# A change to a kernel

A Trainium2 kernel in raw Bass. Each change is traced through the code before it is run; then its result is given, and at the end why.

## The inputs

From the reference program:

~~~python
kernel_name = 'mk_sandwich_d2_jaxref_r8_e8e8c6'
~~~

The reference program's inputs, by name, type and shape:

~~~text
L0_attn_x: float32 [4, 512, 256]
L0_attn_W_in: float32 [1156, 256]
L0_attn_conv_w: float32 [640, 4]
L0_attn_conv_b: float32 [640]
L0_attn_A_log: float32 [4]
L0_attn_dt_bias: float32 [4]
L0_attn_D: float32 [4]
L0_attn_W_out: float32 [256, 512]
L0_ffn_W1: float32 [1024, 256]
L0_ffn_W2: float32 [256, 1024]
L0_ffn_W3: float32 [1024, 256]
L1_attn_memory: float32 [256, 128]
L1_attn_Wq: float32 [1024, 256]
L1_attn_Wk: float32 [1024, 128]
L1_attn_Wv: float32 [1024, 128]
L1_attn_Wo: float32 [256, 1024]
L1_attn_log_beta: float32 [8]
L1_attn_g_state: float32 [256]
L1_attn_b_state: float32 [256]
L1_attn_g_mem: float32 [128]
L1_attn_b_mem: float32 [128]
L1_ffn_ln1_w: float32 [256]
L1_ffn_ln2_w: float32 [256]
L1_ffn_kv_d_w: float32 [256, 64]
L1_ffn_q_d_w: float32 [256, 64]
L1_ffn_k_u_w: float32 [64, 128]
L1_ffn_v_u_w: float32 [64, 256]
L1_ffn_q_u_w: float32 [64, 128]
L1_ffn_rope_k_w: float32 [256, 128]
L1_ffn_rope_q_w: float32 [64, 128]
L1_ffn_o_w: float32 [256, 256]
L1_ffn_sh_gate: float32 [256, 128]
L1_ffn_sh_up: float32 [256, 128]
L1_ffn_sh_down: float32 [128, 256]
L1_ffn_r_gate: float32 [7, 256, 128]
L1_ffn_r_up: float32 [7, 256, 128]
L1_ffn_r_down: float32 [7, 128, 256]
L1_ffn_router_w: float32 [256, 7]
L1_ffn_router_b: float32 [7]
~~~

## The kernel

This version passes the check below. Parts that the changes do not touch are left out, as marked.

~~~python
from contextlib import ExitStack
import itertools
import numpy as np
import concourse.bass as bass
from concourse import mybir
F32 = mybir.dt.float32
BF16 = mybir.dt.bfloat16
ALU = mybir.AluOpType
ACT = mybir.ActivationFunctionType
AX = mybir.AxisListType
P = 128
B, S, D = 4, 512, 256
TPB = S // P
TILES = B * TPB
KD = D // P
# ... lines 16 to 19 left out
HID = 1024
HT = HID // P
NHM, NMEM, MD = 8, 256, 128
KN = NMEM // P
STEPS = 3
NHA, HDA, LAT = 16, 16, 64
NG = 4
NEXP, NR, INTER = 8, 7, 128
# ... lines 28 to 30 left out
VEC = {}
# ... lines 32 to 38 left out
def at(i, per, n):
    return i * per + n
# ... lines 41 to 57 left out
def ssm_block(nc, T, dram):
    X, ident, tri, vec, w_in, w_out = (T[n] for n in ("X", "ident", "tri", "vec", "w_in", "w_out"))
    col = lambda name: vec[:, VEC[name][0]:VEC[name][1]]
    sems = []
    with ExitStack() as ctx:
        def sb(name, shape, dt=F32):
            return ctx.enter_context(nc.sbuf_tensor(name, shape, dt))
        def sem(name):
            sems.append(nc.alloc_semaphore(name=name))
            return sems[-1]
        bank = [ctx.enter_context(nc.psum_tensor(f"m_bank{i}", [P, 512], F32)) for i in range(8)]
# ... lines 69 to 152 left out
        def _(dve):
# ... lines 154 to 208 left out
            def chunks(b, more):
# ... lines 210 to 245 left out
                def chunk_stats(t):
                    dve.wait_ge(o_done, at(b, TPB, t + 1))
                    norm_stats(dve, bank[7][:, 0:D], ostats[:], omv[:]).then_inc(omv_ready, 1)
# ... lines 249 to 348 left out
        def _(act):
            act.wait_ge(T["s_small"], 16 * len(LOAD_SMALL))
            act.activation(neg_a[:], col("A_log"), ACT.Exp).then_inc(a_ready, 1)
# ... lines 352 to 372 left out
            def chunks(b, more):
                def chunk_inputs(t):
# ... lines 375 to 378 left out
                    act.activation(xt[:, t % 2, :], bank[2][:], ACT.Copy).then_inc(xt_ready, 1)
# ... lines 380 to 389 left out
                def chunk_columns(t):
# ... lines 391 to 393 left out
                    act.activation(yzT[:], bank[6][:], ACT.Copy).then_inc(yzT_ready, 1)
                chunk_inputs(0)
                chunk_inputs(1)
                for t in range(TPB):
                    act.wait_ge(yv_ready, at(b, TPB, t + 1))
                    act.activation(ysq[:], yv[:], ACT.Square, scale=float(DI) ** -0.5, accum_out=ms[:]).then_inc(ms_ready, 1)
# ... lines 400 to 413 left out
        def _(pe):
# ... lines 415 to 421 left out
            def projections(b, first):
# ... lines 423 to 428 left out
                for j in range(CJ):
                    n = P if j < NH0 else DS
                    c0 = DI + j * P if j < NH0 else 2 * DI + (j - NH0) * DS
# ... lines 432 to 517 left out
def ffn_block(nc, T):
    X, ident, w1, w3, fly, had = (T[n] for n in ("X", "ident", "w1", "w3", "fly", "had"))
    with ExitStack() as ctx:
# ... lines 521 to 524 left out
        bank = [ctx.enter_context(nc.psum_tensor(f"f_bank{i}", [P, 512], F32)) for i in range(8)]
# ... lines 526 to 533 left out
        hidden = sb("f_hidden", [P, HT, S])
# ... lines 535 to 545 left out
        GATE, UP, ROWS, OUT = 0, 2, 4, 6
# ... lines 547 to 603 left out
        def _(act):
# ... lines 605 to 608 left out
            def group(g, final):
                for j in range(HT):
# ... lines 611 to 613 left out
                    act.activation(act_gate[:, j % 2, :], bank[GATE + j % 2][:], ACT.Silu).then_inc(gate_ready, 1)
# ... lines 615 to 617 left out
            for j in range(HT // 2):
                act.wait_ge(had_done, j + 1)
                act.activation(w2h[:, 2 * j:2 * j + 2, :], bank[j][:], ACT.Copy,
                               scale=float(HID) ** -0.5).then_inc(w2h_ready, 1)
# ... lines 622 to 664 left out
def memory_weights_block(nc, T):
    memory, wq, wk, wv, wo, ident, vec, G1, G2, G3 = (T[n] for n in (
        "memory", "wq", "wk", "wv", "wo", "ident", "vec", "G1", "G2", "G3"))
    col = lambda name: vec[:, VEC[name][0]:VEC[name][1]]
    with ExitStack() as ctx:
# ... lines 670 to 673 left out
        bank = [ctx.enter_context(nc.psum_tensor(f"w_bank{i}", [P, 512], F32)) for i in range(8)]
# ... lines 675 to 719 left out
        def _(act):
            act.activation(beta[:], col("log_beta"), ACT.Exp).then_inc(beta_ready, 1)
            act.wait_ge(mnT_in_psum, 1)
            act.activation(mnT[:], bank[0][:, 0:NMEM], ACT.Identity, scale=col("g_mem"),
                           bias=col("b_mem")).then_inc(mnT_ready, 1)
            act.wait_ge(half_beta, 1)
            for j in range(NHM // 2):
                act.wait_ge(kv_done, 2 * j + 1)
                for i in range(2):
                    last = act.activation(KT[:, 2 * j + i, :], bank[2 * j][:, i * NMEM:(i + 1) * NMEM], ACT.Copy,
                                          scale=beta[:, 2 * j + i:2 * j + i + 1])
                last.then_inc(kt_ready, 1)
            for n, (G, h) in enumerate(products):
                if n % 2 == 0:
                    act.wait_ge(g_done, n + 1)
                    act.activation(G[:, h, :, :], bank[n % 8][:], ACT.Copy).then_inc(act_out, 1)
# ... lines 736 to 773 left out
        self.first, self.last = self.step == 0, self.step == STEPS - 1
def memory_block(nc, T):
    X, ident, vec, G1, G2, G3 = (T[n] for n in ("X", "ident", "vec", "G1", "G2", "G3"))
    col = lambda name, k: vec[:, VEC[name][0] + k:VEC[name][0] + k + 1]
    with ExitStack() as ctx:
# ... lines 779 to 782 left out
        bank = ctx.enter_context(nc.psum_tensor("r_bank", [P, 8, 512], F32))
        SC, TB, ROWS, OUT = 0, 4, 6, 7
# ... lines 785 to 842 left out
        def _(dve):
# ... lines 844 to 899 left out
            def out_stats(a):
# ... lines 901 to 903 left out
                norm_stats(dve, bank[:, OUT, 0:D], ostats[:], omv[:]).then_inc(ostats_ready, 1)
# ... lines 905 to 1065 left out
        def _(act):
            def tile_columns(a):
# ... lines 1068 to 1073 left out
                for i in range(KD):
                    last = act.activation(xnT[:, a.tile % 2, i, :], bank[:, ROWS, i * P:(i + 1) * P], ACT.Identity,
                                          scale=col("g_state", i), bias=col("b_state", i))
# ... lines 1077 to 1094 left out
            def newton_root(a, k):
# ... lines 1096 to 1098 left out
                act.activation(root[:, a.lane], s2[:, a.lane], ACT.Sqrt, scale=1.0 / NMEM).then_inc(root_ready[k], 1)
# ... lines 1100 to 1140 left out
        def _(pe):
            def tile_transpose(a):
# ... lines 1143 to 1147 left out
                for i in range(KD):
                    last = pe.transpose(bank[:, ROWS, i * P:(i + 1) * P], xn[:, a.tile % 2, i * P:(i + 1) * P], ident[:])
# ... lines 1150 to 1165 left out
            def transpose(a, *pairs):
                if not a.live:
                    return
                for p in pairs:
                    if a.m * NPAIR + p >= 2:
                        pe.wait_ge(wT_ready, of_unit(a, NPAIR, p - 1))
                    for _ in range(WARM[p]):
                        pe.matmul(bank[:, TB + p % 2, 0:NMEM], ident[:], G1[:, 0, 0, :], start=True, stop=True)
                    pe.wait_ge(dve_weights, of_unit(a, len(DVE_HEADS), sum(h <= 2 * p + 1 for h in DVE_HEADS)))
                    if any(h // 2 == p for h in ACT_HEADS):
                        pe.wait_ge(act_weights, of_unit(a, len(ACT_HEADS), sum(h <= 2 * p + 1 for h in ACT_HEADS)))
                    for i in range(4):
                        h, piece = 2 * p + i // KN, i % KN
                        last = pe.transpose(bank[:, TB + p % 2, i * P:(i + 1) * P], u[a.lane][:, h, piece * P:(piece + 1) * P],
                                            ident[:])
                    last.then_inc(wT_in_psum, 1)
            def output(a, *pairs):
                if not (a.live and a.last):
                    return
                for p in pairs:
# ... lines 1186 to 1188 left out
                    for i in range(4):
                        h, piece = 2 * p + i // KN, i % KN
                        last = pe.matmul(bank[:, OUT, 0:D], wT[:, a.lane, h, piece, :], G3[:, h, piece, :],
                                         start=h == 0 and piece == 0, stop=h == NHM - 1 and piece == KN - 1)
# ... lines 1193 to 1204 left out
def experts_block(nc, T, out):
    X, ident, vec = T["X"], T["ident"], T["vec"]
    kvq_d, k_pe, q_pe, q_rot, rk_pe, rk_rot = (T[n] for n in ("kvq_d", "k_pe", "q_pe", "q_rot", "rk_pe", "rk_rot"))
    cos_t, sin_t, v_u, o_w = (T[n] for n in ("cos_t", "sin_t", "v_u", "o_w"))
    router, before = T["router"], T["before"]
    gate, up, down = T["gate"], T["up"], T["down"]
    col = lambda name, k: vec[:, VEC[name][0] + k:VEC[name][0] + k + 1]
    HA = HDA + 1
    SLOT = 32
    LOOKS = [[(3, 0)], [(2, 0), (0, 3 * P)], [(1, 0)]]
    NL = 4 * len(LOOKS)
    TURNS = [(3, 0), (3, 1), (3, 2), (3, 3), (2, 0), (2, 1), (2, 2), (0, 0), (1, 0), (1, 1)]
    NT = len(TURNS)
    TURNED = (4, 8, 10)
    SEEN = (4, 4, 4, 4, 8, 8, 8, 8, 12, 12)
    P_AT = [4 * P + 3 * P, 8 * P, 4 * P, 0]
# ... lines 1221 to 1246 stand in the diff
            return ctx.enter_context(nc.sbuf_tensor(name, shape, dt))
        def sem(name):
# ... lines 1249 to 1255 stand in the diff
        rstd = sb("e_rstd", [P, TPB])
        var = sb("e_var", [P, TPB])
        rms = sb("e_rms", [P, TPB])
        omv = sb("e_omv", [P, TPB, 2])
        orstd = sb("e_orstd", [P, TPB])
        x0 = sb("e_x0", [P, TPB, D])
        h_rows = [sb(f"e_h_rows{i}", [P, TPB, D]) for i in range(2)]
        xr = sb("e_xr", [P, TPB, D])
        xT = sb("e_xT", [P, KD, S])
        hT = sb("e_hT", [P, KD, S])
        lat = sb("e_lat", [P, S])
        part_a = sb("e_part_a", [P, 2, S])
        part_b = sb("e_part_b", [P, 2, S])
        KT = sb("e_KT", [P, NG // 2, S])
        QT = sb("e_QT", [P, NG, S])
        V = sb("e_V", [P, TPB, NHA, SLOT])
        NM = sb("e_NM", [P, TPB, 4])
        seen = sb("e_seen", [P, 4, S])
        rows_p = sb("e_rows_p", [P, 4, P_COLS])
        turned = T["mem_arena"][:, 0:4 * P_COLS]
        PT = []
        for kb, c0 in enumerate((0, 16 * P, 28 * P, 36 * P)):
            PT.append(turned[:, c0:c0 + 4 * (TPB - kb) * P].rearrange("p (j q) -> p j q", j=4))
        OT = sb("e_OT", [P, S])
        den = sb("e_den", [P, TPB, 4, 1])
        AO = sb("e_AO", [P, TPB, D])
        AOT = sb("e_AOT", [P, KD, S])
        act_gate = sb("e_act_gate", [P, 2, S])
        squares = act_gate[:].rearrange("p a (t d) -> p (a t) d", d=D)
        hidden = AOT
        ms = sb("e_ms", [P, TPB])
        r3 = sb("e_r3", [P, TPB])
        logits = sb("e_logits", [P, TPB, NR])
        expl = sb("e_expl", [P, TPB, NR])
        prob = sb("e_prob", [P, TPB, NR])
        above = sb("e_above", [P, TPB, NR, NR])
        tie = sb("e_tie", [P, TPB, NR, NR])
        rank = sb("e_rank", [P, TPB, NR])
        w = sb("e_w", [P, TPB, NR])
        wsum = sb("e_wsum", [P, TPB, 1])
        names = ("zeros", "stats", "rms", "xr", "xT_in_psum", "xT", "lat_done", "lat", "a_done", "b_done", "parts", "kq",
                 "v_done", "v", "look", "take", "exp", "tr", "copied", "pv_done", "ot", "o_rows", "ao", "aot_in_psum", "aot",
                 "proj_done", "h", "ms", "r3", "hn", "hT_in_psum", "hT", "logits_done", "logits", "expl", "gate_done",
                 "up_done", "act_gate", "gated", "hidden", "down_done", "acc", "ostats", "orstd", "x_out")
        R = {n: sem("e_" + n) for n in names}
# ... lines 1301 to 1312 stand in the diff
        def _(dve):
            dve.wait_ge(T["s_moe"], 16 * len(LOAD_MOE))
            def row_stats(b):
                for t in range(TPB):
                    dve.bn_stats(stats[:, t, :], X[:, b * TPB + t, :])
                dve.drain()
# ... lines 1319 to 1321 left out
            def rms_rows(b):
                dve.wait_ge(R["rms"], b + 1)
                if b == 1:
                    dve.wait_ge(R["xT_in_psum"], 1)
                elif b:
                    dve.wait_ge(R["hT_in_psum"], b - 1)
                for t in range(TPB):
                    last = dve.tensor_scalar(xr[:, t, :], X[:, b * TPB + t, :], mv[:, t, 0:1], rms[:, t:t + 1],
                                             ALU.subtract, ALU.mult)
                last.then_inc(R["xr"], 1)
            def normed_rows(b):
                for t in range(TPB):
                    dve.tensor_scalar(x0[:, t, :], X[:, b * TPB + t, :], mv[:, t, 0:1], rstd[:, t:t + 1], ALU.subtract,
# ... lines 1335 to 1341 stand in the diff
                dve.scalar_tensor_tensor(part_a[:, n % 2, :], a_bank, scale, cos_t[:], ALU.mult, ALU.mult)
                dve.wait_ge(R["b_done"], at(b, NP, n + 1))
                dve.scalar_tensor_tensor(part_b[:, n % 2, :], b_bank, scale, sin_t[:], ALU.mult,
                                         ALU.mult).then_inc(R["parts"], 1)
            def take(a, g, *ns):
                for n in ns:
                    L = seq(a, g) * NL + n
                    dve.wait_ge(R["look"], L + 1)
                    if L >= 4:
                        dve.wait_ge(R["exp"], L - 3)
                    j = n % 4
# ... lines 1353 to 1365 stand in the diff
                dve.tensor_tensor(heads[:, :, :, g % 2, :], o[:, :, :, 0:HDA], den[:].to_broadcast([P, TPB, 4, HDA]),
                                  ALU.mult).then_inc(R["ao"], 1)
# ... lines 1368 to 1374 stand in the diff
                dve.tensor_scalar(expl[:], expl[:], 1.0, None, ALU.add)
                dve.drain()
                dve.reciprocal(prob[:], expl[:])
                dve.drain()
                p_j = prob[:].unsqueeze(2).to_broadcast([P, TPB, NR, NR])
                p_e = prob[:].unsqueeze(3).to_broadcast([P, TPB, NR, NR])
# ... lines 1381 to 1383 left out
                dve.tensor_tensor(tie[:], tie[:], before[:, :, 0:NR].unsqueeze(1).to_broadcast([P, TPB, NR, NR]),
# ... lines 1385 to 1396 left out
                dve.scalar_tensor_tensor(w[:], w[:], 1.0 / 16.0, wsum[:].to_broadcast([P, TPB, NR]), ALU.mult, ALU.mult)
                dve.drain()
            def gated(b, e):
                dve.wait_ge(R["act_gate"], at(b, NEXP, e + 1))
                dve.scalar_tensor_tensor(act_gate[:, e % 2, :], act_gate[:, e % 2, :], 1.0, bank[gate_bank(b, e)], ALU.add,
                                         ALU.mult).then_inc(R["gated"], 1)
            def hide(b, e):
                dve.wait_ge(R["up_done"], at(b, NEXP, e + 1))
                dve.wait_ge(R["gated"], at(b, NEXP, e + 1))
                dve.tensor_tensor(hidden[:, e % 2, :], bank[up_bank(b, e)], act_gate[:, e % 2, :],
                                  ALU.mult).then_inc(R["hidden"], 1)
            def combine(b, e, half):
                dve.wait_ge(R["down_done"], at(b, NEXP * 2, e * 2 + half + 1))
                for t in (2 * half, 2 * half + 1):
                    share = 1.0 / 16.0 if e == 0 else w[:, t, e - 1:e]
                    last = dve.scalar_tensor_tensor(h_rows[b % 2][:, t, :], bank[down_bank(b, half)][:, t % 2 * D:(t % 2 + 1) * D],
                                                    share, h_rows[b % 2][:, t, :], ALU.mult, ALU.add)
                last.then_inc(R["acc"], 1)
            def out_stats(b):
                dve.wait_ge(R["acc"], at(b, NEXP * 2, NEXP * 2))
# ... lines 1417 to 1432 left out
            def middle(b):
                more = b + 1 < B
                if b >= 0:
                    for t in range(TPB):
                        if t % 2 == 0:
                            dve.wait_ge(R["proj_done"], at(b, 2, t // 2 + 1))
                        dve.tensor_tensor(h_rows[b % 2][:, t, :], x0[:, t, :], bank[2 + t // 2][:, t % 2 * D:(t % 2 + 1) * D],
# ... lines 1440 to 1442 left out
                    if more:
                        dve.wait_ge(R["xT_in_psum"], b + 2)
# ... lines 1445 to 1459 left out
            def overlap(b):
                a, work = b + 1, b >= 0
                for g in range(NG):
                    e0, e1 = 2 * g, 2 * g + 1
                    take(a, g, 0, 1)
                    if work and g:
                        combine(b, e0 - 2, 1)
# ... lines 1467 to 1493 stand in the diff
                        rms_rows(a + 1)
                if work:
                    combine(b, 6, 1)
                    combine(b, 7, 0)
                divide(a, NG - 1)
                if work:
                    combine(b, 7, 1)
            def experts(b):
                for e in range(NEXP):
                    gated(b, e)
                    if e == 0:
                        choose(b)
                    if e:
                        combine(b, e - 1, 0)
                    hide(b, e)
                    if e:
                        combine(b, e - 1, 1)
                    if e == 1:
                        out_rows(b - 1)
                combine(b, NEXP - 1, 0)
                combine(b, NEXP - 1, 1)
# ... lines 1515 to 1530 left out
        def _(pool):
# ... lines 1532 to 1548 left out
            def add_parts(b):
                for n, (kind, g) in enumerate(PARTS):
                    pool.wait_ge(R["parts"], at(b, NP, n + 1))
                    pool.tensor_tensor((QT if kind == "q" else KT)[:, g, :], part_a[:, n % 2, :], part_b[:, n % 2, :],
                                       ALU.add).then_inc(R["kq"], 1)
# ... lines 1554 to 1566 left out
            pool.memset(V[:], 0.0)
            pool.memset(ms[:], 0.0)
            pool.drain()
            pool.memset(V[:, :, :, HDA:HA], 1.0).then_inc(R["zeros"], 1)
# ... lines 1571 to 1578 left out
            inner_norm(B - 1)
            out_norm(B - 2)
            out_norm(B - 1)
        @block.scalar
        def _(act):
# ... lines 1584 to 1590 stand in the diff
                act.activation(lat[:], bank[4], ACT.Copy).then_inc(R["lat"], 1)
            def values(b):
                if b == 0:
                    act.wait_ge(R["zeros"], 1)
                for n in range(2):
# ... lines 1596 to 1602 stand in the diff
                for n in range(2):
                    act.wait_ge(R["aot_in_psum"], at(b, 2, n + 1))
                    for t in (2 * n, 2 * n + 1):
                        last = act.activation(AOT[:, :, t * P:(t + 1) * P],
                                              bank[n][:, t % 2 * D:(t % 2 + 1) * D].rearrange("p (k q) -> p k q", k=KD),
                                              ACT.Copy)
                    last.then_inc(R["aot"], 1)
            def mean_squares(b):
                for t in range(TPB):
                    act.wait_ge(R["h"], at(b, TPB, t + 1))
                    act.activation(squares[:, t, :], h_rows[b % 2][:, t, :], ACT.Square, scale=float(D) ** -0.5,
                                   accum_out=ms[:, t:t + 1]).then_inc(R["ms"], 1)
            def route(b):
                act.wait_ge(R["hT_in_psum"], b + 1)
                for k in range(KD):
                    last = act.activation(hT[:, k, :], bank[2 + k], ACT.Copy, scale=col("ln2_w", k))
                last.then_inc(R["hT"], 1)
                act.wait_ge(R["logits"], b + 1)
                act.activation(expl[:], logits[:], ACT.Exp, scale=-1.0).then_inc(R["expl"], 1)
            def weigh(a, g, *ns):
                for n in ns:
                    L = seq(a, g) * NL + n
                    act.wait_ge(R["take"], L + 1)
                    if seq(a, g):
                        act.wait_ge(R["tr"], (seq(a, g) - 1) * NT + TURNED[n // 4])
                    j = n % 4
                    for i, c0 in LOOKS[n // 4]:
                        width = (i + 1) * P
                        last = act.activation(rows_p[:, j, P_AT[i]:P_AT[i] + width], seen[:, j, c0:c0 + width], ACT.Exp,
                                              scale=-1.0, bias=NM[:, i, j:j + 1])
                    last.then_inc(R["exp"], 1)
            def keep(a, g, *rs):
                for r in rs:
                    i, kb = TURNS[r]
                    act.wait_ge(R["tr"], seq(a, g) * NT + r + 1)
# ... lines 1638 to 1650 stand in the diff
                    act.wait_ge(R["hidden"], at(b, NEXP, e - 1))
                act.activation(act_gate[:, e % 2, :], bank[gate_bank(b, e)], ACT.Tanh, scale=0.5).then_inc(R["act_gate"], 1)
            def middle(b):
                more = b + 1 < B
                if more:
# ... lines 1656 to 1661 left out
                    mean_squares(b)
                if more:
                    values(b + 1)
                if b >= 0:
                    route(b)
# ... lines 1667 to 1694 stand in the diff
                middle(b)
                overlap(b)
            middle(B - 1)
            for e in range(NEXP):
                open_gate(B - 1, e)
        @block.tensor
        def _(pe):
            pe.wait_ge(T["s_moe"], 16 * len(LOAD_MOE))
            pe.wait_ge(T["s_exp"], 16 * len(LOAD_EXP))
            def keep_clock(o, count):
                for _ in range(count):
                    pe.matmul(o[:, 0:2 * P], ident[:], cos_t[:, 0:2 * P], start=True, stop=True)
            def to_columns(first):
                for k in range(KD):
                    for t in range(TPB):
                        last = pe.transpose(bank[first + k][:, t * P:(t + 1) * P], xr[:, t, k * P:(k + 1) * P], ident[:])
# ... lines 1711 to 1717 stand in the diff
                    last = pe.matmul(bank[4], kvq_d[:, k, :], xT[:, k, :], start=k == 0, stop=k == KD - 1)
                last.then_inc(R["lat_done"], 1)
            def values(b):
# ... lines 1721 to 1733 stand in the diff
                    pe.wait_ge(R["acc"], (b - 1) * NEXP * 2)
                if kind == "k":
                    pe.matmul(a_bank, k_pe[:, gs], lat[:], start=True, stop=False)
                    for k in range(KD):
                        last = pe.matmul(a_bank, rk_pe[:, k, gs], xT[:, k, :], start=False, stop=k == KD - 1)
                    last.then_inc(R["a_done"], 1)
                    for k in range(KD):
                        last = pe.matmul(b_bank, rk_rot[:, k, gs], xT[:, k, :], start=k == 0, stop=k == KD - 1)
                else:
                    pe.matmul(a_bank, q_pe[:, gs], lat[:], start=True, stop=True).then_inc(R["a_done"], 1)
                    last = pe.matmul(b_bank, q_rot[:, gs], lat[:], start=True, stop=True)
                last.then_inc(R["b_done"], 1)
            def attended(b):
                pe.wait_ge(R["ao"], seq(b, NG))
                for n in range(2):
                    for t in (2 * n, 2 * n + 1):
                        for k in range(KD):
                            c0 = (t % 2 * KD + k) * P
                            last = pe.transpose(bank[n][:, c0:c0 + P], AO[:, t, k * P:(k + 1) * P], ident[:])
                    last.then_inc(R["aot_in_psum"], 1)
            def project(b):
                for n in range(2):
                    pe.wait_ge(R["aot"], at(b, 2, n + 1))
                    for t in (2 * n, 2 * n + 1):
                        for k in range(KD):
                            last = pe.matmul(bank[2 + n][:, t % 2 * D:(t % 2 + 1) * D], AOT[:, k, t * P:(t + 1) * P],
                                             o_w[:, k, :], start=k == 0, stop=k == KD - 1)
                    last.then_inc(R["proj_done"], 1)
            def route(b):
                pe.wait_ge(R["hT"], b + 1)
                if b + 1 < B:
# ... lines 1765 to 1771 stand in the diff
                more = b + 1 < B
                if more:
                    columns(b + 1)
                if b >= 0:
                    attended(b)
# ... lines 1777 to 1780 left out
                if more:
                    values(b + 1)
                    keys_or_queries(b + 1, 0)
                    keys_or_queries(b + 1, 1)
                if b >= 0:
                    pe.wait_ge(R["hn"], b + 1)
                    to_columns(2).then_inc(R["hT_in_psum"], 1)
                if more:
                    keys_or_queries(b + 1, 2)
                    keys_or_queries(b + 1, 3)
                if b >= 0:
                    route(b)
# ... lines 1793 to 1811 stand in the diff
                    pe.wait_ge(R[name], value)
            def turn(a, g, *rs):
                for r in rs:
# ... lines 1815 to 1854 stand in the diff
                if k:
                    last.then_inc(R["up_done"], 1)
# ... lines 1857 to 1866 stand in the diff
                last.then_inc(R["down_done"], 1)
            def piece(b, g, k):
                e0, e1 = 2 * g, 2 * g + 1
                if b < 0:
                    keep_clock(bank[GATE], 1)
                elif k < 2:
                    gate_half(b, e0, k)
                elif k < 4:
                    up_half(b, e0, k - 2)
                elif k < 6:
                    if g:
                        down_half(b, e0 - 1, k - 4)
                elif k < 8:
                    gate_half(b, e1, k - 6)
                elif k < 10:
                    up_half(b, e1, k - 8)
                else:
# ... lines 1884 to 1899 stand in the diff
                    piece(b, g, 2)
# ... lines 1901 to 1925 stand in the diff
                if work:
                    down_half(b, 7, 0)
                weigh(a, NG - 1)
                if work:
                    down_half(b, 7, 1)
                values_to_rows(a, NG - 1)
            def experts(b):
                for e in range(NEXP):
# ... lines 1934 to 1940 left out
                down_half(b, NEXP - 1, 0)
                down_half(b, NEXP - 1, 1)
# ... lines 1943 to 1947 left out
LOAD_SMALL = ("vec", "ident", "tri")
# ... lines 1949 to 1951 left out
LOAD_MOE = ("kvq_d", "k_pe", "q_pe", "q_rot", "rk_pe", "rk_rot", "cos_t", "sin_t", "v_u", "o_w",
            "router", "before", "mask_q")
LOAD_EXP = ("gate", "up", "down")
def program(nc, dram, shapes, out, upto=4):
# ... lines 1956 to 1959 left out
    with ExitStack() as keep:
        for name in ("s_x", "s_xs", "s_small", "s_ssm", "s_ffn", "s_mem", "s_moe", "s_exp", "s_out"):
            T[name] = keep.enter_context(nc.semaphore(name))
        T["X"] = keep.enter_context(nc.sbuf_tensor("X", [P, TILES, D], F32))
        for name in ("half_neg", "eps", "eps_ssm"):
            T[name] = keep.enter_context(nc.sbuf_tensor(name, [P, 2 * NHM], F32))
        place(keep, ("vec", "ident", "tri") + LOAD_MOE)
        widths = [int(np.prod(shapes[name][1:])) for name in LOAD_MEM]
        T["mem_arena"] = keep.enter_context(nc.sbuf_tensor("mem_arena", [P, sum(widths)], F32))
        for name, at0, width in zip(LOAD_MEM, itertools.accumulate(widths, initial=0), widths):
            view = T["mem_arena"][:, at0:at0 + width]
            T[name] = view.rearrange("p (a b) -> p a b", a=shapes[name][1]) if len(shapes[name]) == 3 else view
        with ExitStack() as layer0:
            place(layer0, ("w_in", "w_out") + LOAD_FFN)
            T["fly"] = layer0.enter_context(nc.sbuf_tensor("fly", [P, HT, D], F32))
# ... lines 1975 to 1979 left out
        place(keep, LOAD_EXP)
# ... lines 1981 to 2002 left out
def rows(a, parts=P):
    return np.ascontiguousarray(a.reshape(-1, parts, a.shape[-1]).transpose(1, 0, 2))
def shape_constants():
    f = np.float32
    ident = np.eye(P, dtype=f)
# ... lines 2008 to 2011 left out
    rd = HDA // 2
# ... lines 2013 to 2017 left out
    for o in range(0, P, HDA):
        cos_t[o:o + rd] = 1.0
        cos_t[o + rd:o + rd + 4] = cos
        cos_t[o + rd + 4:o + HDA] = cos
        sin_t[o + rd:o + rd + 4] = -sin
        sin_t[o + rd + 4:o + HDA] = sin
    before = np.zeros((P, NR, NEXP), f)
    for e in range(NR):
# ... lines 2026 to 2028 left out
    return {"ident": ident, "tri": tri, "had": had, "cos_t": cos_t, "sin_t": sin_t,
            "before": before, "mask_q": mask_q}
def lay_out(i):
# ... lines 2032 to 2034 left out
    out["x"] = np.ascontiguousarray(g("L0_attn_x").reshape(TILES, P, D).transpose(1, 0, 2))
# ... lines 2036 to 2043 left out
    for j in range(CJ):
        c0, n = (j * P, P) if j < NH0 else (DI + (j - NH0) * DS, DS)
        vec[0:n, VEC["conv_w"][0] + j * DCONV:VEC["conv_w"][0] + (j + 1) * DCONV] = cw[c0:c0 + n]
        vec[0:n, VEC["conv_b"][0] + j] = cb[c0:c0 + n]
    put("log_beta", rep(g("L1_attn_log_beta")))
    for name, key in (("g_state", "L1_attn_g_state"), ("b_state", "L1_attn_b_state"), ("ln1_w", "L1_ffn_ln1_w"),
# ... lines 2050 to 2053 left out
    out["w_in"] = rows(g("L0_attn_W_in").T)
    out["w_out"] = rows(g("L0_attn_W_out").T)
    out["w1"] = rows(g("L0_ffn_W1").T)
    out["w3"] = rows(g("L0_ffn_W3").T)
    out["w2"] = rows(g("L0_ffn_W2").T)
    out["memory"] = rows(g("L1_attn_memory"))
# ... lines 2060 to 2113 left out
~~~

## The check

Each version is built for the chip and then run in the instruction-level simulator with its race detector on. The run must end, and the outputs must be finite and agree with the reference within bounds. A version can fail by a data race, a semaphore race, a deadlock, NaN or inf, wrong values, a read of memory that it has not written, or a refusal by the build. The simulator fills memory that was never written with NaN and refuses most reads of bytes that still belong to an earlier tile.

## Change 1, to the kernel above

~~~diff
--- before.py
+++ after.py
@@ -1221,26 +1221,28 @@
     P_COLS = 10 * P
     PARTS = [("k", 0), ("q", 0), ("q", 1), ("k", 1), ("q", 2), ("q", 3)]
     NP = len(PARTS)
-    t_users, t_use, t_bank, o_bank = [], {}, {}, {}
-    def t_turn(a, g, r):
-        t_use[a, g, r], t_bank[a, g, r] = len(t_users), len(t_users) % 2
-        t_users.append(("copied", (a * NG + g) * NT + r + 1))
+    t_users, t_use = [], {}
+    def t_take(a, g, r, name, count):
+        t_use[a, g, r] = len(t_users)
+        t_users.append((name, count))
+    def t_turns(a, g, *rs):
+        for r in rs:
+            t_take(a, g, r, "copied", (a * NG + g) * NT + r + 1)
+    def t_values(a, g):
+        t_take(a, g, "values", "ot", a * NG + g + 1)
     def t_rows(a, g):
-        t_use[a, g, NT], o_bank[a, g] = len(t_users), len(t_users) % 2
-        t_users.append(("ao", a * NG + g + 1))
+        t_take(a, g, "rows", "ao", a * NG + g + 1)
     for a in range(B):
         for g in range(NG):
             if g:
-                t_turn(a, g - 1, 8)
-                t_turn(a, g - 1, 9)
-            for r in range(4):
-                t_turn(a, g, r)
+                t_turns(a, g - 1, 8, 9)
+                t_values(a, g - 1)
+            t_turns(a, g, 0, 1, 2, 3)
             if g:
                 t_rows(a, g - 1)
-            for r in range(4, 8):
-                t_turn(a, g, r)
-        t_turn(a, NG - 1, 8)
-        t_turn(a, NG - 1, 9)
+            t_turns(a, g, 4, 5, 6, 7)
+        t_turns(a, NG - 1, 8, 9)
+        t_values(a, NG - 1)
         t_rows(a, NG - 1)
     with ExitStack() as ctx:
         def sb(name, shape, dt=F32):
@@ -1249,7 +1251,7 @@
             return ctx.enter_context(nc.semaphore(name))
         banks = ctx.enter_context(nc.psum_tensor("e_banks", [P, 8, 512], F32))
         bank = [banks[:, i, :] for i in range(8)]
-        LOOK, TURN, VALUES, GATE, UP, DOWN = 0, 2, 4, 5, 6, 7
+        LOOK, TURN, GATE, UP = 0, 4, 6, 7
         stats = sb("e_stats", [P, TPB, 6])
         ostats = sb("e_ostats", [P, TPB, 6])
         mv = sb("e_mv", [P, TPB, 2])
@@ -1301,12 +1303,16 @@
         block = ctx.enter_context(nc.Block())
         def seq(a, g):
             return a * NG + g
+        def t_bank(a, g, r):
+            return TURN + t_use[a, g, r] % 2
+        def part_banks(n):
+            return (UP, GATE) if n % 2 == 0 else (0, 1)
         def gate_bank(b, e):
             return GATE if b + 1 < B or e % 2 == 0 else 0
         def up_bank(b, e):
             return UP if b + 1 < B or e % 2 == 0 else 1
         def down_bank(b, half):
-            return DOWN if b + 1 < B or half == 0 else VALUES
+            return (GATE, UP)[half] if b + 1 < B else 2 + half
         def heads_of(g):
             return [8 * (g // 2) + 2 * j + g % 2 for j in range(4)]
         @block.vector
@@ -1335,7 +1341,7 @@
                                       ALU.mult)
             def rope(b, n):
                 scale = 1.0 if PARTS[n][0] == "k" else float(HDA) ** -0.5
-                a_bank, b_bank = (bank[7], bank[4]) if n % 2 == 0 else (bank[0], bank[1])
+                a_bank, b_bank = (bank[i] for i in part_banks(n))
                 dve.wait_ge(R["a_done"], at(b, NP, n + 1))
                 if b * NP + n >= 2:
                     dve.wait_ge(R["kq"], at(b, NP, n - 1))
@@ -1353,13 +1359,13 @@
                     for i, c0 in LOOKS[n // 4]:
                         width = (i + 1) * P
                         last = dve.tensor_tensor_reduce(out=seen[:, j, c0:c0 + width],
-                                                        in0=bank[LOOK + n % 2][:, c0:c0 + width],
+                                                        in0=bank[LOOK + j][:, c0:c0 + width],
                                                         in1=T["mask_q"][:, S - width:], scale=-1.0, scalar=-MASKED,
                                                         op0=ALU.add, op1=ALU.min, accum_out=NM[:, i, j:j + 1])
                     last.then_inc(R["take"], 1)
             def divide(a, g):
                 dve.wait_ge(R["o_rows"], seq(a, g) + 1)
-                o = bank[TURN + o_bank[a, g]].rearrange("p (i j c) -> p i j c", i=TPB, j=4)
+                o = bank[t_bank(a, g, "rows")].rearrange("p (i j c) -> p i j c", i=TPB, j=4)
                 dve.reciprocal(den[:], o[:, :, :, HDA:HA])
                 dve.drain()
                 heads = AO[:, :, g // 2 * P:(g // 2 + 1) * P].rearrange("p i (j r c) -> p i j r c", j=4, r=2)
@@ -1368,7 +1374,7 @@
             def route(b):
                 dve.wait_ge(R["logits_done"], b + 1)
                 rb = vec[:, VEC["router_b"][0]:VEC["router_b"][1]]
-                dve.tensor_tensor(logits[:], bank[UP][:, 0:TPB * NR].rearrange("p (t e) -> p t e", e=NR),
+                dve.tensor_tensor(logits[:], bank[5][:, 0:TPB * NR].rearrange("p (t e) -> p t e", e=NR),
                                   rb.unsqueeze(1).to_broadcast([P, TPB, NR]), ALU.add).then_inc(R["logits"], 1)
             def choose(b):
                 dve.wait_ge(R["expl"], b + 1)
@@ -1467,27 +1473,25 @@
                     take(a, g, 2, 3)
                     if work:
                         gated(b, e0)
+                        hide(b, e0)
                     take(a, g, 4, 5)
-                    if work:
-                        hide(b, e0)
-                        if g:
-                            combine(b, e0 - 1, 0)
+                    if work and g:
+                        combine(b, e0 - 1, 0)
                     take(a, g, 6, 7)
                     if work and g:
                         combine(b, e0 - 1, 1)
                     if g:
                         divide(a, g - 1)
+                    if work:
+                        gated(b, e1)
+                    take(a, g, 8, 9, 10, 11)
+                    if work:
+                        hide(b, e1)
+                        combine(b, e0, 0)
                     if work and g == 0:
                         choose(b)
                     if work and b and g == 2:
                         out_rows(b - 1)
-                    take(a, g, 8, 9)
-                    if work:
-                        gated(b, e1)
-                    take(a, g, 10, 11)
-                    if work:
-                        hide(b, e1)
-                        combine(b, e0, 0)
                     if g == 1 and a + 1 < B:
                         row_stats(a + 1)
                     if g == 3 and a + 1 < B:
@@ -1584,7 +1588,7 @@
             def columns(b):
                 act.wait_ge(R["xT_in_psum"], b + 1)
                 for k in range(KD):
-                    last = act.activation(xT[:, k, :], bank[5 + k], ACT.Copy, scale=col("ln1_w", k))
+                    last = act.activation(xT[:, k, :], bank[2 + k], ACT.Copy, scale=col("ln1_w", k))
                 last.then_inc(R["xT"], 1)
             def latent(b):
                 act.wait_ge(R["lat_done"], b + 1)
@@ -1596,7 +1600,7 @@
                     act.wait_ge(R["v_done"], at(b, 2, n + 1))
                     for t in range(2):
                         last = act.activation(V[:, 2 * n + t, :, 0:HDA],
-                                              bank[5 + n][:, t * D:(t + 1) * D].rearrange("p (h c) -> p h c", c=HDA),
+                                              bank[4 + n][:, t * D:(t + 1) * D].rearrange("p (h c) -> p h c", c=HDA),
                                               ACT.Copy)
                     last.then_inc(R["v"], 1)
             def attended(b):
@@ -1638,13 +1642,13 @@
                     if seq(a, g):
                         act.wait_ge(R["pv_done"], seq(a, g))
                     act.activation(PT[kb][:, :, (i - kb) * P:(i - kb + 1) * P],
-                                   bank[TURN + t_bank[a, g, r]].rearrange("p (j q) -> p j q", j=4),
+                                   bank[t_bank(a, g, r)].rearrange("p (j q) -> p j q", j=4),
                                    ACT.Copy).then_inc(R["copied"], 1)
             def attention_out(a, g):
                 act.wait_ge(R["pv_done"], seq(a, g) + 1)
                 if seq(a, g):
                     act.wait_ge(R["o_rows"], seq(a, g))
-                act.activation(OT[:], bank[VALUES], ACT.Copy).then_inc(R["ot"], 1)
+                act.activation(OT[:], bank[t_bank(a, g, "values")], ACT.Copy).then_inc(R["ot"], 1)
             def open_gate(b, e):
                 act.wait_ge(R["gate_done"], at(b, NEXP, e + 1))
                 if e >= 2:
@@ -1667,28 +1671,35 @@
             def overlap(b):
                 a, work = b + 1, b >= 0
                 for g in range(NG):
+                    weigh(a, g, 0)
                     if g:
                         keep(a, g - 1, 8)
-                    weigh(a, g, 0, 1)
+                    weigh(a, g, 1)
                     if g:
                         keep(a, g - 1, 9)
-                    weigh(a, g, 2, 3)
+                    weigh(a, g, 2)
                     if work:
                         open_gate(b, 2 * g)
+                    weigh(a, g, 3)
                     if g:
                         attention_out(a, g - 1)
-                    keep(a, g, 0, 1)
-                    weigh(a, g, 4, 5)
-                    keep(a, g, 2)
-                    weigh(a, g, 6, 7)
-                    keep(a, g, 3)
-                    keep(a, g, 4, 5)
-                    weigh(a, g, 8, 9)
+                    keep(a, g, 0)
+                    weigh(a, g, 4)
+                    keep(a, g, 1)
+                    weigh(a, g, 5)
+                    keep(a, g, 2, 3)
+                    weigh(a, g, 6)
                     if work:
                         open_gate(b, 2 * g + 1)
+                    weigh(a, g, 7)
+                    keep(a, g, 4)
+                    weigh(a, g, 8)
+                    keep(a, g, 5)
+                    weigh(a, g, 9)
                     keep(a, g, 6)
-                    weigh(a, g, 10, 11)
+                    weigh(a, g, 10)
                     keep(a, g, 7)
+                    weigh(a, g, 11)
                 keep(a, NG - 1, 8, 9)
                 attention_out(a, NG - 1)
             for b in range(-1, B - 1):
@@ -1711,7 +1722,7 @@
                 return last
             def columns(b):
                 pe.wait_ge(R["xr"], b + 1)
-                to_columns(5).then_inc(R["xT_in_psum"], 1)
+                to_columns(2).then_inc(R["xT_in_psum"], 1)
             def latents(b):
                 pe.wait_ge(R["xT"], b + 1)
                 for k in range(KD):
@@ -1721,13 +1732,13 @@
                 pe.wait_ge(R["lat"], b + 1)
                 for n in range(2):
                     for t in (2 * n, 2 * n + 1):
-                        last = pe.matmul(bank[5 + n][:, t % 2 * D:(t % 2 + 1) * D], lat[:, t * P:(t + 1) * P], v_u[:],
+                        last = pe.matmul(bank[4 + n][:, t % 2 * D:(t % 2 + 1) * D], lat[:, t * P:(t + 1) * P], v_u[:],
                                          start=True, stop=True)
                     last.then_inc(R["v_done"], 1)
             def keys_or_queries(b, n):
                 kind, g = PARTS[n]
                 gs = slice(g * P, (g + 1) * P)
-                a_bank, b_bank = (bank[7], bank[4]) if n % 2 == 0 else (bank[0], bank[1])
+                a_bank, b_bank = (bank[i] for i in part_banks(n))
                 if n >= 2:
                     pe.wait_ge(R["parts"], at(b, NP, n - 1))
                 elif n == 0 and b >= 2:
@@ -1765,7 +1776,7 @@
                     pe.wait_ge(R["v"], at(b + 1, 2, 2))
                 for t in range(TPB):
                     for k in range(KD):
-                        last = pe.matmul(bank[UP][:, t * NR:(t + 1) * NR], hT[:, k, t * P:(t + 1) * P], router[:, k, :],
+                        last = pe.matmul(bank[5][:, t * NR:(t + 1) * NR], hT[:, k, t * P:(t + 1) * P], router[:, k, :],
                                          start=k == 0, stop=k == KD - 1)
                 last.then_inc(R["logits_done"], 1)
             def middle(b):
@@ -1793,19 +1804,19 @@
                 if more:
                     keys_or_queries(b + 1, 4)
                     keys_or_queries(b + 1, 5)
-            def look(a, g, *ns):
-                for n in ns:
-                    L = seq(a, g) * NL + n
-                    if g == 0 and n == 0:
-                        pe.wait_ge(R["kq"], (a + 1) * NP)
-                    elif L >= 2:
-                        pe.wait_ge(R["take"], L - 1)
-                    j = n % 4
-                    hp = slice(SLOT * j, SLOT * (j + 1))
-                    for i, c0 in LOOKS[n // 4]:
-                        last = pe.matmul(bank[LOOK + n % 2][:, c0:c0 + (i + 1) * P], QT[hp, g, i * P:(i + 1) * P],
+            def look(a, g, part):
+                L = seq(a, g) * NL + 4 * part
+                if g == 0 and part == 0:
+                    pe.wait_ge(R["kq"], (a + 1) * NP)
+                else:
+                    pe.wait_ge(R["take"], L)
+                for i, c0 in LOOKS[part]:
+                    for j in range(4):
+                        hp = slice(SLOT * j, SLOT * (j + 1))
+                        last = pe.matmul(bank[LOOK + j][:, c0:c0 + (i + 1) * P], QT[hp, g, i * P:(i + 1) * P],
                                          KT[hp, g // 2, 0:(i + 1) * P], start=True, stop=True)
-                    last.then_inc(R["look"], 1)
+                        if (i, c0) == LOOKS[part][-1]:
+                            last.then_inc(R["look"], 1)
             def t_free(use):
                 if use >= 2:
                     name, value = t_users[use - 2]
@@ -1815,40 +1826,41 @@
                     i, kb = TURNS[r]
                     pe.wait_ge(R["exp"], seq(a, g) * NL + SEEN[r])
                     t_free(t_use[a, g, r])
+                    o = bank[t_bank(a, g, r)]
                     for j in range(4):
-                        last = pe.transpose(bank[TURN + t_bank[a, g, r]][:, j * P:(j + 1) * P],
-                                            rows_p[:, j, P_AT[i] + kb * P:P_AT[i] + (kb + 1) * P], ident[:])
+                        last = pe.transpose(o[:, j * P:(j + 1) * P], rows_p[:, j, P_AT[i] + kb * P:P_AT[i] + (kb + 1) * P], ident[:])
                     last.then_inc(R["tr"], 1)
             def weigh(a, g):
                 pe.wait_ge(R["copied"], (seq(a, g) + 1) * NT)
-                if seq(a, g):
-                    pe.wait_ge(R["ot"], seq(a, g))
-                if g == 0:
-                    pe.wait_ge(R["v"], at(a, 2, 2))
+                t_free(t_use[a, g, "values"])
+                o = bank[t_bank(a, g, "values")]
                 for kb in range(TPB):
                     for j, head in enumerate(heads_of(g)):
-                        last = pe.matmul(bank[VALUES][SLOT * j:SLOT * (j + 1), kb * P:], V[:, kb, head, :], PT[kb][:, j, :],
+                        last = pe.matmul(o[SLOT * j:SLOT * (j + 1), kb * P:], V[:, kb, head, :], PT[kb][:, j, :],
                                          start=kb == 0, stop=kb == TPB - 1)
                 last.then_inc(R["pv_done"], 1)
             def values_to_rows(a, g):
                 pe.wait_ge(R["ot"], seq(a, g) + 1)
-                t_free(t_use[a, g, NT])
+                t_free(t_use[a, g, "rows"])
+                o = bank[t_bank(a, g, "rows")]
                 for i in range(TPB):
-                    last = pe.transpose(bank[TURN + o_bank[a, g]][:, i * P:(i + 1) * P], OT[:, i * P:(i + 1) * P], ident[:])
+                    last = pe.transpose(o[:, i * P:(i + 1) * P], OT[:, i * P:(i + 1) * P], ident[:])
                 last.then_inc(R["o_rows"], 1)
             def gate_half(b, e, k):
-                if k == 0 and b + 1 < B and e:
-                    pe.wait_ge(R["gated"], at(b, NEXP, e))
-                elif k == 0 and b + 1 == B and e >= 2:
+                if k == 0 and b + 1 < B and e >= 2:
+                    pe.wait_ge(R["acc"], at(b, NEXP * 2, 2 * (e - 2) + 1))
+                elif k == 0 and b + 1 < B and e:
+                    pe.wait_ge(R["gated"], at(b, NEXP, 1))
+                elif k == 0 and e >= 2:
                     pe.wait_ge(R["gated"], at(b, NEXP, e - 1))
                 last = pe.matmul(bank[gate_bank(b, e)], gate[:, e, k, :], hT[:, k, :], start=k == 0, stop=k == KD - 1)
                 if k:
                     last.then_inc(R["gate_done"], 1)
             def up_half(b, e, k):
-                if k == 0 and e == 0:
-                    pe.wait_ge(R["logits"], b + 1)
-                elif k == 0 and b + 1 < B:
-                    pe.wait_ge(R["hidden"], at(b, NEXP, e))
+                if k == 0 and b + 1 < B and e >= 2:
+                    pe.wait_ge(R["acc"], at(b, NEXP * 2, 2 * (e - 2) + 2))
+                elif k == 0 and b + 1 < B and e:
+                    pe.wait_ge(R["hidden"], at(b, NEXP, 1))
                 elif k == 0 and e >= 2:
                     pe.wait_ge(R["hidden"], at(b, NEXP, e - 1))
                 last = pe.matmul(bank[up_bank(b, e)], up[:, e, k, :], hT[:, k, :], start=k == 0, stop=k == KD - 1)
@@ -1857,10 +1869,10 @@
             def down_half(b, e, half):
                 pe.wait_ge(R["hidden"], at(b, NEXP, e + 1))
                 n = e * 2 + half
-                if b + 1 < B and b * NEXP * 2 + n:
-                    pe.wait_ge(R["acc"], at(b, NEXP * 2, n))
-                elif b + 1 == B and n >= 2:
+                if b + 1 < B and e + 1 == NEXP or b + 1 == B and e:
                     pe.wait_ge(R["acc"], at(b, NEXP * 2, n - 1))
+                elif b + 1 < B:
+                    pe.wait_ge(R["hidden" if half else "gated"], at(b, NEXP, e + 2))
                 for t in (2 * half, 2 * half + 1):
                     last = pe.matmul(bank[down_bank(b, half)][:, t % 2 * D:(t % 2 + 1) * D],
                                      hidden[:, e % 2, t * P:(t + 1) * P], down[:, e, :], start=True, stop=True)
@@ -1884,16 +1896,13 @@
                     down_half(b, e0, 0)
             def overlap(b):
                 a, work = b + 1, b >= 0
-                if not work:
-                    pe.wait_ge(R["v"], 2)
                 for g in range(NG):
-                    look(a, g, 0, 1)
+                    look(a, g, 0)
                     if work and g:
                         down_half(b, 2 * g - 2, 1)
                     piece(b, g, 0)
                     if g:
                         turn(a, g - 1, 8)
-                    look(a, g, 2, 3)
                     piece(b, g, 1)
                     if g:
                         turn(a, g - 1, 9)
@@ -1901,25 +1910,23 @@
                     if g:
                         weigh(a, g - 1)
                     piece(b, g, 3)
-                    look(a, g, 4, 5)
+                    look(a, g, 1)
                     piece(b, g, 4)
                     turn(a, g, 0, 1)
-                    look(a, g, 6, 7)
                     piece(b, g, 5)
                     turn(a, g, 2)
                     piece(b, g, 6)
                     turn(a, g, 3)
+                    piece(b, g, 7)
                     if g:
                         values_to_rows(a, g - 1)
-                    look(a, g, 8, 9)
-                    piece(b, g, 7)
+                    look(a, g, 2)
+                    piece(b, g, 8)
                     turn(a, g, 4, 5)
-                    look(a, g, 10, 11)
-                    piece(b, g, 8)
+                    piece(b, g, 9)
                     turn(a, g, 6)
-                    piece(b, g, 9)
+                    piece(b, g, 10)
                     turn(a, g, 7)
-                    piece(b, g, 10)
                 if work:
                     down_half(b, 6, 1)
                 turn(a, NG - 1, 8, 9)
~~~

### Trace

1. The diff in order.
- Turn tables: `t_turn`/`o_bank` become `t_take`, and each group gains a "values" use freed by `ot`.
- Banks: LOOK 0-3, TURN 4-5, GATE 6, UP 7. VALUES and DOWN go.
- Helpers: `t_bank`, `part_banks` (7,6)/(0,1), `down_bank` = GATE/UP, or 2/3 for the last sample.
- DVE: `rope`, `take`, `divide` and `route` (bank 5) follow; `overlap` is reordered.
- ACT: `columns` reads 2,3; `values` reads 4,5; `keep`, `attention_out` and `overlap` change.
- PE: `to_columns(2)`, `values` 4,5, `keys_or_queries`, router bank 5, `look` by part, `weigh` without its `ot` and `v` waits, new waits in gate/up/down, `overlap` reordered and its first `v` wait removed.

2. Turn ring. For g>=1 the table order is 8, 9, values(g-1), 0, 1, 2, 3, rows(g-1), 4, 5, 6, 7. PE issues turn 8, turn 9, `weigh`, turns 0-3, `values_to_rows`, turns 4-7: identical. The sample ends 8, 9, values, rows in both. Use u takes bank 4+u%2 and waits for the reader of u-2, the same bank. Values waits for copied(8), turn 0 for copied(9), turn 1 for `ot`, rows for copied(2), turn 5 for `ao`. Across samples turn 0 waits for `ot` and turn 1 for `ao`. Every reader is named, so the ring is covered.

3. What does the middle put into 4 and 5, which the ring does not list? `latents(b+1)` writes bank 4 after `columns` and, for b>=0, `attended(b)`; if the unseen call follows where its numbering suggests, `wait_ge(R["ao"], seq(b, NG))` has passed, which is the last use of the ring. `values` waits `lat`, so bank 4 has been read. Router logits wait `v` = 2(b+2), then write bank 5. For the last sample, bank 5 is free through `ao`.
The next turn(a,0,0) waits exp for four looks. ACT issues those after its `values` copies and after `act.wait_ge(R["logits"], b + 1)`. The Trainium skill's PSUM page calls the ScalarE queue strict FIFO, so the exp increment covers both reads. For b=-1 the same chain covers the copies.

4. Does removing the `v` waits expose V? `weigh` waits copied (seq+1)*10. Those copies stand behind the V writes on ACT, and ACT itself waited `zeros`. Ordered.

5. Banks 2,3. Look part 2 of g=3 is read by take 8..11. `rms_rows(a+1)` is issued after those takes on DVE, and PE `columns` waits `xr`. `project` overwrites 2,3: ACT `attended` gives `aot`. Lines 1656-1661 and 1777-1780 are left out, so that xT is read first is not fully printed; PE's `latents` waits `xT`, and the visible calls leave places for it before `project`. `to_columns(2)` after `hn` follows DVE's reads. PE `route` waits `hT` before the next looks.

6. Banks 0,1,6,7 in the middle. `attended` writes 0,1 after `ao`, which follows all takes. Part 0 of sample b' writes 7,6: for b'=2 the wait is acc>=16, all experts of sample 0; b'=1 had only `keep_clock` in 6, with no reader. Part 1 writes 0,1 after PE has waited `aot`. Parts 2..5 wait `parts` n-1, the same pair's previous readers. look(a,0,0) waits kq (a+1)*6, so all ropes are finished before looks, the clock matmuls or the first gate write.

7. Look. Part k writes four banks after take >= L. Trip seq=0 part 1: take>=4; seq=1 part 0: take>=12. The increments come on the last (i,c0), once per j, in j order; take n waits L+1 and reads bank n%4. For part 1, the four 384-column matmuls precede the four 128-column ones, so bank j is complete at its increment. Each row tile keeps its own bank, which meets the row-tile rule on the PSUM page. A second `start=True` clears bits, not data, and nothing accumulates. `seen` reuse still waits exp L-3.

8. Experts, b<3. GATE runs gate0, gate1, down(0,0), gate2, down(1,0), gate3, down(2,0) and on. gate1 waits gated 1; gate2 waits acc 1, combine(0,0); gate3 acc 3, combine(1,0). down(0,0) waits gated 2, down(1,0) gated 3. UP: up1 waits hidden 1; down(0,1) waits hidden 2; up2 waits acc 2; down(1,1) waits hidden 3. Tail: down(7,0) waits acc 13, combine(6,0); down(7,1) acc 14, combine(6,1). All right.
`hidden` slot: down(e-2,1) precedes up(e) on PE, and `hide` waits `up_done`.

9. Last sample. Gate 0 in bank 6 and up 0 in 7 need combine(7,0) and combine(7,1) of sample 2. The latter follows `divide`, so `ao` alone does not cover it. DVE's `h` additions are later, and PE waits `hn` and `hT`; closed there. Gate/up 1 use 0,1 after `aot`. Down 0 uses 2,3 after `hT`; down(1,0) waits acc 1 and down(1,1) acc 2, as required.

10. Deadlock, middle trip g=1 (e0=2, e1=3).
- PE look 0 needs take 12, available. down(0,1) needs hide(1), which DVE did at the end of g=0. gate2 needs combine(0,0), also done there.
- turn 8 needs exp 12. ACT reaches w11 after keep 7; PE turn 7 is before this point. up2 needs combine(0,1), after take 1; take 1 needs w9 of g=0, reached after keep 5.
- `weigh` needs keep 9, after w1. DVE takes 2,3, then gated(2), hide(2); up 2 completes at piece 3 with no need of a later DVE item.
- look 1, then down(1,0) needs gated(2). turn 0 needs w3. ACT's attention_out needs `pv_done`, already issued. down(1,1) needs hide(2). gate3 needs combine(1,0), after take 5, which needs w1.
- turn 3 needs keep 1, after w4 and take 4. Rows need keep 2. DVE divide waits these rows with takes 6,7 already issued, so w6, open 3 and w7 proceed.
- gated(3) precedes take 8; look 2 needs only takes 0 to 7 of this group. turn 5 needs `ao`, up3 needs combine(1,1), both before gated(3). hide(3) needs piece 9, then combine(2,0) needs piece 10, whose gated(3) is done.

11. Is there a cycle at either edge? g=0 has no downs until piece 10, which waits gated(1). `choose` comes after combine(0,0), whose share is the constant; combine(1,0) reads `w` in g=1. Tail: DVE combine(6,1), combine(7,0), divide, combine(7,1); PE down(6,1), turns, down(7,0), weigh, down(7,1), rows. Rows come after down(7,1), which needs only combine(6,1). No cycle.

12. Operands and arithmetic. `weigh` starts each quadrant at kb=0 over all 512 columns, so old ring contents do not leak. Eight banks remain allocated. Dropped names do not occur in the printed lines; the left-out lines cannot be checked.

13. Weighing: no fault is found. The riskiest new access is the down output sharing GATE/UP, closed by `pe.wait_ge(R["acc"], at(b, NEXP * 2, 2 * (e - 2) + 1))` with its UP twin, and by the gated/hidden e+2 wait. Next is bank 5 from logits to turns, closed by exp through ACT. The forecast is a pass, with residual doubt over the unseen middle lines.

Verdict before the run: it passes the check (chance of passing: 88 in 100).

### Result

The version passed the check. It also gave the right result on a Trainium2 chip.

## Why change 1 passed

A near version failed with a data race:

~~~text
PsumBankConflict: PSUM bank conflict (core 0): DVE READ(e_banks) and the earlier PE WRITE(e_banks) both use PSUM bank 5, partitions 0-31, and nothing orders them: the earlier instruction is PE instruction #3338 and engine DVE is only synchronized with PE instructions through #3330.
Prior Instruction I-18753 :  PE Matmult out=[dt.float32@e_banks_set+2944:[[4096, 128], [1, 128]]] in=[dt.float32@ident_set:[[128, 128], [1, 128]], dt.float32@e_xr_set+896:[[1024, 128], [1, 128]]] start_tensor_calc=True stop_tensor_calc=True is_transpose=True tile_size=(128, 128) tile_position=(0, 0)  update:S[e_xT_in_psum]++1
[cut]
~~~

From that version to this one:

~~~diff
--- before.py
+++ after.py
@@ -1589,5 +1589,5 @@
                 act.wait_ge(R["xT_in_psum"], b + 1)
                 for k in range(KD):
-                    last = act.activation(xT[:, k, :], bank[4 + k], ACT.Copy, scale=col("ln1_w", k))
+                    last = act.activation(xT[:, k, :], bank[2 + k], ACT.Copy, scale=col("ln1_w", k))
                 last.then_inc(R["xT"], 1)
             def latent(b):
@@ -1723,5 +1723,5 @@
             def columns(b):
                 pe.wait_ge(R["xr"], b + 1)
-                to_columns(4).then_inc(R["xT_in_psum"], 1)
+                to_columns(2).then_inc(R["xT_in_psum"], 1)
             def latents(b):
                 pe.wait_ge(R["xT"], b + 1)
~~~

The easiest place to break is where `columns(b + 1)` puts its transposes. PE waits only `pe.wait_ge(R["xr"], b + 1)`. At g == 3, DVE issues `rms_rows(a + 1)`, which signals `xr`, before `divide(a, NG - 1)`.

The ring has 48 uses per sample. The last, use 47, is "rows", so `divide` reads bank 4 + 1 = 5. `to_columns(4)` writes banks 4 and 5, and nothing holds it until that read.

The message fits. Offset 2944 is bank 5, column 384, and `e_xr_set+896` is t = 3, k = 1. That PE transpose increments `e_xT_in_psum` and is unordered with a DVE read of bank 5. The message does not print the DVE instruction; `divide` is the likely one.

With `to_columns(2)`, banks 2 and 3 were last read by takes 10 and 11. These stand before `rms_rows` on DVE, whose queue a skill page calls strict FIFO, so `xr` orders those reads before the transposes. The ACT side reads the same place through `bank[2 + k]`. The last ring reader is then covered by `pe.wait_ge(R["ao"], seq(b, NG))`. The rule that no two engines may touch one bank and quadrant unordered comes from the message and the PSUM skill page.

The trace in hindsight. Step 5 decided it: takes 8 to 11 precede `rms_rows(a+1)`, and PE waits `xr`. It did not say that `divide` comes after `xr`, which is why bank 5 would be unsafe; step 13 ranked other accesses as riskier.

Step 11 is false in "which needs only combine(6,1)": `down_half(b, 7, 1)` also waits `hidden` for count 8 of the sample. `down(7,0)` has already waited for the same count, so no cycle arises.

Steps 3, 5 and 12 rested partly on left-out lines: where `latents` is called, the `xT` order before `project`, and the dropped names. The passing run settles these for the simulator, and the chip run gave the right result.

To carry over. When PSUM banks are reassigned, take the semaphore that the new writer waits on and list which reads of that bank its signalling engine issues before and after the increment; a read issued after it is not covered by that wait, and here another bank cured it.
